# Reordering the per-group steps of the pipelined layer norm and routing pass on the vector and sync queues

A Trainium2 kernel in raw Bass, reviewed for correctness before it was run.

## The reference

~~~python
import numpy as np
import jax
import jax.numpy as jnp
def _softmax(x, axis=-1):
    return jax.nn.softmax(x, axis=axis)
def _gelu(x):
    return jax.nn.gelu(x, approximate=True)
def _silu(x):
    return jax.nn.silu(x)
def _sigmoid(x):
    return jax.nn.sigmoid(x)
def _layernorm(x, axis=-1, eps=1e-05):
    m = jnp.mean(x, axis=axis, keepdims=True)
    v = jnp.var(x, axis=axis, keepdims=True)
    return (x - m) / jnp.sqrt(v + eps)
def _scatter_add(tgt, idx, src, axis=0):
    return tgt.at[idx].add(src)
def _segment_sum(src, seg, n):
    return jax.ops.segment_sum(src, seg, n)
kernel_name = 'mk_prb_d2_jaxref_r8_509bee'
def setup_inputs(seed: int=0):
    np.random.seed(seed)
    _w = jnp.asarray
    def _L0_attn_setup():
        import jax, jax.numpy as jnp
        import numpy as np
        import math
        B, N, D, H = (1, 512, 128, 16)
        HS = D // H
        NEG_INF = -10000.0
        key = jax.random.key(seed)
        k1, k2, k3, k4, k5 = jax.random.split(key, 5)
        return {'encodings': jax.random.normal(k1, (B, N, D), dtype=jnp.float32), 'attn_W': jax.random.normal(k2, (D, 3 * D), dtype=jnp.float32) * 0.02, 'attn_b': jax.random.normal(k3, (3 * D,), dtype=jnp.float32) * 0.02, 'out_W': jax.random.normal(k4, (D, D), dtype=jnp.float32) * 0.02, 'out_b': jax.random.normal(k5, (D,), dtype=jnp.float32) * 0.02}
    _L0_attn_in = _L0_attn_setup()
    def _L0_ffn_setup():
        import jax, jax.numpy as jnp
        import numpy as np
        TOP_K = 2
        key = jax.random.key(seed)
        ks = jax.random.split(key, 6)
        B, T, D, H, E = (4, 256, 128, 512, 8)
        s = 0.02
        return {'x': jax.random.normal(ks[0], (B, T, D), dtype=jnp.float32), 'Wg': jax.random.normal(ks[1], (E, D), dtype=jnp.float32) * s, 'W1': jax.random.normal(ks[2], (E, H, D), dtype=jnp.float32) * s, 'b1': jax.random.normal(ks[3], (E, H), dtype=jnp.float32) * s, 'W2': jax.random.normal(ks[4], (E, D, H), dtype=jnp.float32) * s, 'b2': jax.random.normal(ks[5], (E, D), dtype=jnp.float32) * s}
    _L0_ffn_in = _L0_ffn_setup()
    def _L1_attn_setup():
        import jax, jax.numpy as jnp
        import numpy as np
        DIM = 128
        key = jax.random.key(seed)
        kx, kw = jax.random.split(key)
        x = jax.random.normal(kx, (4, 256, DIM), dtype=jnp.float32)
        W_qkv = jax.random.normal(kw, (3 * DIM, DIM), dtype=jnp.float32) * DIM ** (-0.5)
        return {'x': x, 'W_qkv': W_qkv}
    _L1_attn_in = _L1_attn_setup()
    def _L1_ffn_setup():
        import jax, jax.numpy as jnp
        import numpy as np
        H = 128
        DFF = 512
        E_ROUTED = 7
        TOP_K = 2
        def _swiglu(flat, gate_w, up_w, down_w):
            g = flat @ gate_w.T
            up = flat @ up_w.T
            return jax.nn.silu(g) * up @ down_w.T
        key = jax.random.key(seed)
        ks = jax.random.split(key, 8)
        s = 0.02
        return {'x': jax.random.normal(ks[0], (4, 256, H), jnp.float32), 'shared_up': jax.random.normal(ks[1], (DFF, H), jnp.float32) * s, 'shared_gate': jax.random.normal(ks[2], (DFF, H), jnp.float32) * s, 'shared_down': jax.random.normal(ks[3], (H, DFF), jnp.float32) * s, 'routed_up': jax.random.normal(ks[4], (E_ROUTED, DFF, H), jnp.float32) * s, 'routed_gate': jax.random.normal(ks[5], (E_ROUTED, DFF, H), jnp.float32) * s, 'routed_down': jax.random.normal(ks[6], (E_ROUTED, H, DFF), jnp.float32) * s, 'router_w': jax.random.normal(ks[7], (E_ROUTED, H), jnp.float32) * 0.02}
    _L1_ffn_in = _L1_ffn_setup()
    _d = {'L0_attn_encodings': _L0_attn_in['encodings'], 'L0_attn_attn_W': _L0_attn_in['attn_W'], 'L0_attn_attn_b': _L0_attn_in['attn_b'], 'L0_attn_out_W': _L0_attn_in['out_W'], 'L0_attn_out_b': _L0_attn_in['out_b'], 'L0_ffn_Wg': _L0_ffn_in['Wg'], 'L0_ffn_W1': _L0_ffn_in['W1'], 'L0_ffn_b1': _L0_ffn_in['b1'], 'L0_ffn_W2': _L0_ffn_in['W2'], 'L0_ffn_b2': _L0_ffn_in['b2'], 'L1_attn_W_qkv': _L1_attn_in['W_qkv'], 'L1_ffn_shared_up': _L1_ffn_in['shared_up'], 'L1_ffn_shared_gate': _L1_ffn_in['shared_gate'], 'L1_ffn_shared_down': _L1_ffn_in['shared_down'], 'L1_ffn_routed_up': _L1_ffn_in['routed_up'], 'L1_ffn_routed_gate': _L1_ffn_in['routed_gate'], 'L1_ffn_routed_down': _L1_ffn_in['routed_down'], 'L1_ffn_router_w': _L1_ffn_in['router_w']}
    _x0 = _d['L0_attn_encodings']
    _d['L0_attn_encodings'] = jax.random.normal(jax.random.fold_in(jax.random.key(seed), 1), (32, 256, 128), dtype=_x0.dtype)
    del _x0
    return _d
def reference(L0_attn_encodings, L0_attn_attn_W, L0_attn_attn_b, L0_attn_out_W, L0_attn_out_b, L0_ffn_Wg, L0_ffn_W1, L0_ffn_b1, L0_ffn_W2, L0_ffn_b2, L1_attn_W_qkv, L1_ffn_shared_up, L1_ffn_shared_gate, L1_ffn_shared_down, L1_ffn_routed_up, L1_ffn_routed_gate, L1_ffn_routed_down, L1_ffn_router_w):
    def _L0_attn_ref(encodings, attn_W, attn_b, out_W, out_b):
        import jax, jax.numpy as jnp
        import numpy as np
        import math
        B, N, D, H = (1, 512, 128, 16)
        HS = D // H
        NEG_INF = -10000.0
        b, n, d = encodings.shape
        qkv = encodings @ attn_W + attn_b
        qkv = qkv.reshape(b, n, H, 3 * HS).transpose(0, 2, 1, 3)
        q, k, v = jnp.split(qkv, 3, axis=-1)
        scores = jnp.einsum('bhki,bhqi->bhkq', k, q) / math.sqrt(HS)
        mask = jnp.arange(n)[:, None] <= jnp.arange(n)[None, :]
        scores = jnp.where(mask, scores, jnp.float32(NEG_INF))
        prob = jax.nn.softmax(scores, axis=2)
        combined = jnp.einsum('bhkq,bhkl->bhql', prob, v)
        out = combined.transpose(0, 2, 1, 3).reshape(b, n, d)
        return out @ out_W + out_b
    def _L0_ffn_ref(x, Wg, W1, b1, W2, b2):
        import jax, jax.numpy as jnp
        import numpy as np
        TOP_K = 2
        B, T, D = x.shape
        N = B * T
        xf = x.reshape(N, D)
        logits = jnp.einsum('nd,ed->ne', xf, Wg)
        top_logits, top_idx = jax.lax.top_k(logits, TOP_K)
        top_w = jax.nn.softmax(top_logits, axis=-1)
        h = jax.nn.gelu(jnp.einsum('nd,ehd->neh', xf, W1) + b1[None], approximate=False)
        all_out = jnp.einsum('neh,edh->ned', h, W2) + b2[None]
        selected = jnp.take_along_axis(all_out, top_idx[:, :, None], axis=1)
        out = jnp.sum(selected * top_w[:, :, None], axis=1)
        return out.reshape(B, T, D)
    def _L1_attn_ref(x, W_qkv):
        import jax, jax.numpy as jnp
        import numpy as np
        DIM = 128
        qkv = jnp.einsum('bnd,ed->bne', x, W_qkv)
        B, N, _ = qkv.shape
        qkv = qkv.reshape(B, N, 3, DIM).transpose(2, 0, 1, 3)
        q, k, v = (qkv[0], qkv[1], qkv[2])
        scale = DIM ** (-0.5)
        attn = jnp.einsum('bnd,bmd->bnm', q * scale, k)
        attn = jax.nn.softmax(attn, axis=-1)
        out = jnp.einsum('bnm,bmd->bnd', attn, v)
        return out
    def _L1_ffn_ref(x, shared_up, shared_gate, shared_down, routed_up, routed_gate, routed_down, router_w):
        import jax, jax.numpy as jnp
        import numpy as np
        H = 128
        DFF = 512
        E_ROUTED = 7
        TOP_K = 2
        def _swiglu(flat, gate_w, up_w, down_w):
            g = flat @ gate_w.T
            up = flat @ up_w.T
            return jax.nn.silu(g) * up @ down_w.T
        orig_shape = x.shape
        flat = x.reshape(-1, H)
        out = _swiglu(flat, shared_gate, shared_up, shared_down)
        logits = flat @ router_w.T
        probs = jax.nn.softmax(logits, axis=-1)
        top_vals, top_idx = jax.lax.top_k(probs, TOP_K)
        top_vals = top_vals / (top_vals.sum(-1, keepdims=True) + 1e-09)
        combine = jnp.sum(jax.nn.one_hot(top_idx, E_ROUTED, dtype=flat.dtype) * top_vals[..., None], axis=1)
        routed = jnp.zeros_like(flat)
        for e in range(E_ROUTED):
            eo = _swiglu(flat, routed_gate[e], routed_up[e], routed_down[e])
            routed = routed + combine[:, e:e + 1] * eo
        return (out + routed).reshape(orig_shape)
    x = L0_attn_encodings
    xn = _layernorm(x, axis=-1)
    x = x + _L0_attn_ref(xn, L0_attn_attn_W, L0_attn_attn_b, L0_attn_out_W, L0_attn_out_b) + _L0_ffn_ref(xn, L0_ffn_Wg, L0_ffn_W1, L0_ffn_b1, L0_ffn_W2, L0_ffn_b2)
    xn = _layernorm(x, axis=-1)
    x = x + _L1_attn_ref(xn, L1_attn_W_qkv) + _L1_ffn_ref(xn, L1_ffn_shared_up, L1_ffn_shared_gate, L1_ffn_shared_down, L1_ffn_routed_up, L1_ffn_routed_gate, L1_ffn_routed_down, L1_ffn_router_w)
    return x
_drawn_inputs = setup_inputs
def setup_inputs(seed=0):
    import zlib
    import numpy as np
    out = dict(_drawn_inputs(seed))
    spreads = {}
    factors = {'L0_attn_attn_W': 6.237,
     'L0_attn_attn_b': 8.0,
     'L0_attn_out_W': 5.272,
     'L0_ffn_b1': 8.0,
     'L0_ffn_b2': 3.639,
     'L1_ffn_shared_up': 4.884,
     'L1_ffn_shared_gate': 4.876,
     'L1_ffn_shared_down': 4.838,
     'L1_ffn_routed_up': 6.899,
     'L1_ffn_routed_gate': 6.948,
     'L1_ffn_routed_down': 6.907,
     'L1_ffn_router_w': 8.0}
    for name, (base, spread) in spreads.items():
        noise = np.random.default_rng([zlib.crc32(name.encode()), seed]).standard_normal(out[name].shape)
        drawn = base * np.exp(spread * noise) if base else spread * noise
        out[name] = jnp.asarray(drawn.astype(out[name].dtype))
    for name, factor in factors.items():
        out[name] = (out[name] * factor).astype(out[name].dtype)
    return out
~~~

## The kernel before

This version passed the check below.

Parts that the change does not touch are left out, as marked.

~~~python
from contextlib import ExitStack
import numpy as np
import concourse.bass as bass
from concourse import mybir
from concourse.alu_op_type import AluOpType as ALU
F32 = mybir.dt.float32
F32R = mybir.dt.float32r
BF16 = mybir.dt.bfloat16
I32 = mybir.dt.int32
ACT = mybir.ActivationFunctionType
AX = mybir.AxisListType
P = 128
D = 128
BATCH, SEQ = 32, 256
TOKENS = BATCH * SEQ
TILES = TOKENS // P
GROUP = 4
GROUPS = TILES // GROUP
H, HS = 16, D // 16
HG, HM = 4, 4
HID = 512
CH = HID // P
E0, E1 = 8, 7
TOP = 2
FT = 256
NT0, NT1 = ((TOP * TOKENS + e * (FT - 1)) // FT for e in (E0, E1))
ROWS = FT * (NT0 + 1)
ZEROED = 16 * P
NEG = -1.0e30
EPS = 1e-5
C_ID, C_TRI, C_ONE, C_MB, C_RM, C_SEL, C_REV, C_TB = 0, 128, 256, 384, 512, 516, 1028, 1036
C_ALL = C_TB + NT0
def shape_constants():
    p = np.arange(P)
    c = np.zeros((P, C_ALL), np.float32)
    c[:, C_ID:C_ID + P] = np.eye(P)
    c[:, C_TRI:C_TRI + P] = p[:, None] < p[None, :]
    c[:, C_ONE:C_ONE + P] = 1.0
    c[:, C_MB:C_MB + P] = np.where(p[None, :] > p[:, None], NEG, 0.0)
    c[:, C_RM:C_RM + HM] = (p[:, None] % 32) // HS == np.arange(HM)[None]
    for m in range(HM):
        c[m, C_SEL + m * P:C_SEL + (m + 1) * P] = 1.0
        c[HM + m, C_SEL + m * P:C_SEL + (m + 1) * P] = 1.0
    c[:, C_REV:C_REV + 8] = 8 - np.arange(8)
    c[:, C_TB:C_TB + NT0] = FT * np.arange(NT0)
    return c
class Routing:
    def __init__(self, ctx, nc, name, experts, tiles):
        sb = lambda n, s, d: ctx.enter_context(nc.sbuf_tensor(f"{name}_{n}", s, d))
        self.experts, self.tiles = experts, tiles
        self.weight = [sb(f"weight{k}", [P, TILES], F32) for k in range(TOP)]
        self.slot = [sb(f"slot{k}", [P, TILES], I32) for k in range(TOP)]
        self.expert_of_tile = sb("expert_of_tile", [1, tiles], I32)
def weighted_add(nc, x, tile, got, weight):
    at = x[:, bass.ds(tile, 1), :].squeeze(1)
    return nc.vector.scalar_tensor_tensor(at, got, weight[:, bass.ds(tile, 1)], at, ALU.mult, ALU.add)
def norm_and_route(nc, layer, x, xn, xnT, const, const_bf, gateT, routing, gated_softmax, background,
                   x_in=None, const_loaded=None, const_bf_set=None, results=None):
    E = routing.experts
    ident = const[:, C_ID:C_ID + P]
    with ExitStack() as ctx:
        sb = lambda n, s, d=F32: ctx.enter_context(nc.sbuf_tensor(f"{layer}_{n}", s, d))
        pb = lambda n, s, d=F32: ctx.enter_context(nc.psum_tensor(f"{layer}_{n}", s, d))
        sem = lambda n: ctx.enter_context(nc.semaphore(f"{layer}_{n}"))
        stats = [sb(f"stats{i}", [P, GROUP, 6]) for i in range(2)]
        dmean, mean, var, root, rstd, shift, newton = (
            [sb(f"{n}{i}", [P, GROUP]) for i in range(2)] for n in ("dmean", "mean", "var", "root", "rstd", "shift", "newton"))
        logits = sb("logits", [P, TILES, E])
        score, hot1, hot2, base = (sb(n, [P, TILES, E]) for n in ("score", "hot1", "hot2", "base"))
        hits = sb("hits", [P, TILES, E], BF16)
        top1, top2, first, t1, t2, t3 = (sb(n, [P, TILES]) for n in ("top1", "top2", "first", "t1", "t2", "t3"))
        upto = sb("upto", [P, TILES, E])
        padded_i = sb("padded_i", [P, E], I32)
        total, padded, ends, starts = (sb(n, [P, E]) for n in ("total", "padded", "ends", "starts"))
        passed = sb("passed", [1, routing.tiles, E])
        expert_f = sb("expert_f", [1, routing.tiles])
        xn_now = [sb(f"xn_now{i}", [P, GROUP, P]) for i in range(2)]
        xnT_now = [sb(f"xnT_now{i}", [P, GROUP * P]) for i in range(2)]
        got = [[[sb(f"got{i}_{t}_{k}", [P, D]) for k in range(TOP)] for t in range(GROUP)] for i in range(2)] if results else None
        xn_kept = [sem(f"xn_kept{i}") for i in range(2)]
        xnT_kept = [sem(f"xnT_kept{i}") for i in range(2)]
        group_in = [sem(f"group_in{i}") for i in range(2)]
        turned = [pb(f"turned{i}", [P, GROUP * P]) for i in range(2)]
        logit_ps = [pb(f"logit_ps{i}", [P, GROUP, E]) for i in range(2)]
        within = pb("within", [P, TILES * E])
        in_tile = pb("in_tile", [P, TILES * E])
        half_added, added, moments_ready, stats_ready, xn_ready, turned_ready, xnT_ready = (
            sem(n) for n in ("half_added", "added", "moments_ready", "stats_ready", "xn_ready", "turned_ready", "xnT_ready"))
        logit_ready, logit_read, hits_ready, counts_ready = (sem(n) for n in ("logit_ready", "logit_read", "hits_ready", "counts_ready"))
        exp_asked, exp_ready, chain = (sem(n) for n in ("exp_asked", "exp_ready", "chain"))
        var_ready, root_ready = sem("var_ready"), sem("root_ready")
        block = ctx.enter_context(nc.Block())
        def wait(eng, semaphore, value):
            if not isinstance(value, int) or value > 0:
                eng.wait_ge(semaphore, value)
        def steps(eng, step):
            for g in range(3):
                step(g, g % 2, g // 2, range(g + 1))
            with eng.Fori(0, (GROUPS - 4) // 2) as r:
                step(2 * r + 3, 1, r + 1, range(4))
                step(2 * r + 4, 0, r + 2, range(4))
            for g in range(GROUPS - 1, GROUPS + 3):
                step(g, g % 2, g // 2, range(max(0, g - GROUPS + 1), 4))
        @block.vector
        def _(dve):
            done = [0]
            def chained(ins):
                done[0] += 1
                ins.then_inc(chain, 1)
                dve.wait_ge(chain, done[0])
            def take_group(g, i, turn):
                if results is None:
                    dve.wait_ge(group_in[i], 16 * turn + 16)
                    return
                dve.wait_ge(group_in[i], 16 * TOP * GROUP * turn + 16 * TOP * GROUP)
                for k, after in enumerate((half_added, added)):
                    if k:
                        dve.wait_ge(half_added, g + 1)
                    for t in range(GROUP):
                        last = weighted_add(nc, x, GROUP * g + t, got[i][t][k][:], results[1].weight[k])
                    last.then_inc(after, 1)
                dve.wait_ge(added, g + 1)
            def moments(g, i):
                for t in range(GROUP):
                    last = nc.vector.bn_stats(stats[i][:, t, :], x[:, bass.ds(GROUP * g + t, 1), :].squeeze(1))
                last.then_inc(moments_ready, 1)
                dve.wait_ge(moments_ready, 5 * g + 1)
                m_even, q_even, m_odd, q_odd = (stats[i][:, :, n] for n in (1, 2, 4, 5))
                nc.vector.tensor_tensor(mean[i][:], m_even, m_odd, ALU.add)
                nc.vector.tensor_tensor(dmean[i][:], m_even, m_odd, ALU.subtract).then_inc(moments_ready, 1)
                nc.vector.tensor_tensor(var[i][:], q_even, q_odd, ALU.add).then_inc(moments_ready, 1)
                dve.wait_ge(moments_ready, 5 * g + 3)
                nc.vector.tensor_tensor(dmean[i][:], dmean[i][:], dmean[i][:], ALU.mult).then_inc(moments_ready, 1)
                nc.vector.tensor_scalar(var[i][:], var[i][:], 1.0 / D, EPS, ALU.mult, ALU.add).then_inc(moments_ready, 1)
                dve.wait_ge(moments_ready, 5 * g + 5)
                nc.vector.scalar_tensor_tensor(var[i][:], dmean[i][:], 0.25, var[i][:], ALU.mult, ALU.add).then_inc(var_ready, 1)
            def inverse_root(g, i):
                dve.wait_ge(root_ready, g + 1)
                ops = (lambda: nc.vector.reciprocal(rstd[i][:], root[i][:]),
                       lambda: nc.vector.tensor_tensor(newton[i][:], rstd[i][:], rstd[i][:], ALU.mult),
                       lambda: nc.vector.tensor_tensor(newton[i][:], newton[i][:], var[i][:], ALU.mult),
                       lambda: nc.vector.tensor_scalar(newton[i][:], newton[i][:], -0.5, 1.5, ALU.mult, ALU.add),
                       lambda: nc.vector.tensor_tensor(rstd[i][:], rstd[i][:], newton[i][:], ALU.mult),
                       lambda: nc.vector.scalar_tensor_tensor(shift[i][:], mean[i][:], -0.5, rstd[i][:], ALU.mult, ALU.mult))
                for n, op in enumerate(ops):
                    op().then_inc(stats_ready, 1)
                    if n + 1 < len(ops):
                        dve.wait_ge(stats_ready, 6 * g + n + 1)
            def step(g, i, turn, stages):
                if 0 in stages:
                    take_group(g, i, turn)
                    moments(g, i)
                if 1 in stages:
                    inverse_root(g - 1, 1 - i)
                if 3 in stages:
                    dve.wait_ge(logit_ready, g - 2)
                    nc.vector.tensor_copy(logits[:, bass.ds(GROUP * (g - 3), GROUP), :], logit_ps[1 - i][:]).then_inc(logit_read, 1)
            steps(dve, step)
            if const_loaded is not None:
                dve.wait_ge(*const_loaded)
            dve.wait_ge(logit_read, GROUPS)
            wide = lambda a: a[:].unsqueeze(2).to_broadcast([P, TILES, E])
            rev = const[:, C_REV:C_REV + E].unsqueeze(1).to_broadcast([P, TILES, E])
            for top, hot in ((top1, hot1), (top2, hot2)):
                src = logits if hot is hot1 else base
                chained(nc.vector.reduce_max(top[:], src[:], AX.X))
                chained(nc.vector.tensor_tensor(score[:], src[:], wide(top), ALU.is_ge))
                chained(nc.vector.tensor_tensor(score[:], score[:], rev, ALU.mult))
                chained(nc.vector.reduce_max(first[:], score[:], AX.X))
                chained(nc.vector.tensor_tensor(hot[:], score[:], wide(first), ALU.is_equal))
                if hot is hot1:
                    chained(nc.vector.scalar_tensor_tensor(base[:], hot1[:], -3.0e38, logits[:], ALU.mult, ALU.add))
            nc.vector.tensor_tensor(hits[:], hot1[:], hot2[:], ALU.add).then_inc(hits_ready, 1)
            if gated_softmax:
                chained(nc.vector.tensor_tensor(base[:], logits[:], wide(top1), ALU.subtract))
                nc.vector.tensor_tensor(t1[:], top2[:], top1[:], ALU.subtract).then_inc(exp_asked, 1)
                dve.wait_ge(exp_ready, 1)
                chained(nc.vector.reduce_sum(t2[:], score[:], AX.X))
                chained(nc.vector.reciprocal(t2[:], t2[:]))
                chained(nc.vector.tensor_tensor(t3[:], t1[:], t2[:], ALU.mult))
                chained(nc.vector.tensor_tensor(first[:], t2[:], t3[:], ALU.add))
                chained(nc.vector.tensor_scalar(first[:], first[:], 1e-9, None, ALU.add))
                chained(nc.vector.reciprocal(first[:], first[:]))
                nc.vector.tensor_tensor(routing.weight[0][:], t2[:], first[:], ALU.mult)
                chained(nc.vector.tensor_tensor(routing.weight[1][:], t3[:], first[:], ALU.mult))
            else:
                nc.vector.tensor_tensor(t1[:], top2[:], top1[:], ALU.subtract).then_inc(exp_asked, 1)
                dve.wait_ge(exp_ready, 1)
                chained(nc.vector.tensor_scalar(t2[:], t1[:], 1.0, None, ALU.add))
                chained(nc.vector.reciprocal(routing.weight[0][:], t2[:]))
                chained(nc.vector.tensor_tensor(routing.weight[1][:], t1[:], routing.weight[0][:], ALU.mult))
            dve.wait_ge(counts_ready, 1)
            here = in_tile[:].rearrange("p (t e) -> p t e", e=E)
            before = within[:].rearrange("p (t e) -> p t e", e=E)
            ones = const[:, C_ONE:C_ONE + TILES]
            for e in range(E):
                last = nc.vector.tensor_tensor_scan(upto[:, :, e], ones, here[:, :, e], 0.0, ALU.mult, ALU.add)
            chained(last)
            chained(nc.vector.tensor_scalar(padded_i[:], upto[:, TILES - 1, :], float(FT - 1), None, ALU.add))
            chained(nc.vector.tensor_scalar(padded_i[:], padded_i[:], FT.bit_length() - 1, FT.bit_length() - 1,
                                            ALU.arith_shift_right, ALU.arith_shift_left))
            chained(nc.vector.tensor_copy(padded[:], padded_i[:]))
            chained(nc.vector.tensor_tensor_scan(ends[:], const[:, C_ONE:C_ONE + E], padded[:], 0.0, ALU.mult, ALU.add))
            chained(nc.vector.tensor_tensor(starts[:], ends[:], padded[:], ALU.subtract))
            chained(nc.vector.tensor_tensor(upto[:], upto[:], here, ALU.subtract))
            chained(nc.vector.tensor_tensor(upto[:], upto[:], before, ALU.add))
            chained(nc.vector.tensor_tensor(base[:], upto[:], starts[:].unsqueeze(1).to_broadcast([P, TILES, E]), ALU.add))
            for k, hot in enumerate((hot1, hot2)):
                chained(nc.vector.tensor_tensor(score[:], base[:], hot[:], ALU.mult))
                chained(nc.vector.reduce_sum(first[:], score[:], AX.X))
                chained(nc.vector.tensor_copy(routing.slot[k][:], first[:]))
            n = routing.tiles
            chained(nc.vector.tensor_tensor(
                passed[:], const[0:1, C_TB:C_TB + n].unsqueeze(2).to_broadcast([1, n, E]),
                ends[0:1, :].unsqueeze(1).to_broadcast([1, n, E]), ALU.is_ge))
            chained(nc.vector.reduce_sum(expert_f[:], passed[:], AX.X))
            chained(nc.vector.tensor_scalar(expert_f[:], expert_f[:], float(E - 1), None, ALU.min))
            chained(nc.vector.tensor_copy(routing.expert_of_tile[:], expert_f[:]))
        @block.sync
        def _(sp):
            def step(g, i, turn, stages):
                if 0 in stages and results is None:
                    wait(sp, group_in[i], 16 * turn)
                    sp.dma_start(x[:, bass.ds(GROUP * g, GROUP), :],
                                 x_in[bass.ds(GROUP * P * g, GROUP * P), :].rearrange("(t p) d -> p t d", p=P)).then_inc(group_in[i], 16)
                if 1 in stages:
                    sp.wait_ge(xn_ready, g)
                    sp.dma_start(xn[:, bass.ds(GROUP * (g - 1), GROUP), :], xn_now[1 - i][:]).then_inc(xn_kept[1 - i], 16)
                if 2 in stages:
                    sp.wait_ge(xnT_ready, g - 1)
                    sp.dma_start(xnT[:, bass.ds(GROUP * P * (g - 2), GROUP * P)], xnT_now[i][:]).then_inc(xnT_kept[i], 16)
            steps(sp, step)
            for i in range(2):
                sp.wait_ge(xn_kept[i], 16 * (GROUPS // 2))
                sp.wait_ge(xnT_kept[i], 16 * (GROUPS // 2))
        @block.gpsimd
        def _(pool):
            if results is not None:
                for t in range(TILES):
                    g, i = t // GROUP, t // GROUP % 2
                    if g > 1 and t % GROUP == 0:
                        pool.wait_ge(added, g - 1)
                    for k in range(TOP):
                        at = bass.IndirectOffsetOnAxis(ap=results[1].slot[k][:, t:t + 1], axis=0)
                        nc.gpsimd.indirect_dma_start(got[i][t % GROUP][k][:], None, results[0], at).then_inc(group_in[i], 16)
            background(pool)
        @block.scalar
        def _(act):
            def normalise(g, i, turn):
                act.wait_ge(stats_ready, 6 * g + 6)
                wait(act, turned_ready, g - 1)
                wait(act, xn_kept[i], 16 * turn)
                for t in range(GROUP):
                    last = nc.scalar.activation(xn_now[i][:, t:t + 1, :], x[:, bass.ds(GROUP * g + t, 1), :], ACT.Identity,
                                                bias=shift[i][:, t:t + 1], scale=rstd[i][:, t:t + 1])
                last.then_inc(xn_ready, 1)
            def take_turned(g, i, turn):
                act.wait_ge(turned_ready, g + 1)
                wait(act, logit_ready, g - 1)
                wait(act, xnT_kept[i], 16 * turn)
                nc.scalar.activation(xnT_now[i][:], turned[i][:], ACT.Copy).then_inc(xnT_ready, 1)
            def step(g, i, turn, stages):
                if 0 in stages:
                    act.wait_ge(var_ready, g + 1)
                    wait(act, stats_ready, 6 * (g - 1))
                    nc.scalar.activation(root[i][:], var[i][:], ACT.Sqrt).then_inc(root_ready, 1)
                if 1 in stages:
                    normalise(g - 1, 1 - i, turn - 1 + i)
                if 2 in stages:
                    take_turned(g - 2, i, turn - 1)
            steps(act, step)
            act.wait_ge(exp_asked, 1)
            if gated_softmax:
                nc.scalar.activation(score[:], base[:], ACT.Exp)
            nc.scalar.activation(t1[:], t1[:], ACT.Exp).then_inc(exp_ready, 1)
        @block.tensor
        def _(pe):
            def turn_group(g, i):
                pe.wait_ge(xn_ready, g + 1)
                wait(pe, xnT_ready, g - 1)
                for t in range(GROUP):
                    last = nc.tensor.transpose(turned[i][:, t * P:(t + 1) * P], xn_now[i][:, t, :], ident)
                last.then_inc(turned_ready, 1)
            def score_experts(g, i):
                pe.wait_ge(xnT_ready, g + 1)
                wait(pe, logit_read, g - 1)
                for t in range(GROUP):
                    last = nc.tensor.matmul(logit_ps[i][:, t, :], xnT_now[i][:, t * P:(t + 1) * P], gateT[:, 0:E],
                                            start=(t == 0), stop=(t == GROUP - 1), skip_group_check=True)
                last.then_inc(logit_ready, 1)
            def step(g, i, turn, stages):
                if 1 in stages:
                    turn_group(g - 1, 1 - i)
                if 2 in stages:
                    score_experts(g - 2, i)
            if const_loaded is not None:
                pe.wait_ge(*const_loaded)
            steps(pe, step)
            if const_bf_set is not None:
                pe.wait_ge(const_bf_set, 1)
            pe.wait_ge(hits_ready, 1)
            flat = hits[:].rearrange("p t e -> p (t e)")
            nc.tensor.matmul(within[:], const_bf[:, C_TRI:C_TRI + P], flat, start=True, stop=True)
            nc.tensor.matmul(in_tile[:], const_bf[:, C_ONE:C_ONE + P], flat, start=True, stop=True).then_inc(counts_ready, 1)
START = 16
UNROLL = 6
NY = 3
class Tile:
    def __init__(self, turn, place):
        self.turn, self.place = turn + place // UNROLL, place % UNROLL
    @property
    def i(self):
        return UNROLL * self.turn + self.place
    def back(self, n):
        return Tile(self.turn, self.place - n)
    def loaded(self):
        return START + 32 * self.turn + 32
    def gathered(self):
        return 16 * TOP * (FT // P) * (self.turn + 1)
    def stored(self):
        return START + 16 * (UNROLL // NY) * self.turn + 16 * (self.place // NY + 1)
def over_tiles(eng, first, end, body):
    turns = (end - first) // UNROLL
    if turns > 1:
        with eng.Fori(0, turns) as r:
            for u in range(UNROLL):
                body(Tile(r, first + u))
        first += turns * UNROLL
    for i in range(first, end):
        body(Tile(0, i))
def pack_cols(gated):
    return 3 * HID if gated else 2 * HID + CH + D
def expert_tiles(nc, layer, tiles, const, packs, gated, routed, rows_in, rows_out, routing, x=None, xnT=None, out=None):
    ident = const[:, C_ID:C_ID + P]
    W = pack_cols(gated)
    S = FT // P
    with ExitStack() as ctx:
        sb = lambda n, s, d=F32: ctx.enter_context(nc.sbuf_tensor(f"{layer}_{n}", s, d))
        pb = lambda n, s, d=F32: ctx.enter_context(nc.psum_tensor(f"{layer}_{n}", s, d))
        sem = lambda n: ctx.enter_context(nc.semaphore(f"{layer}_{n}"))
        pack = [sb(f"pack{i}", [P, W]) for i in range(UNROLL if routed else 1)]
        tok = [sb(f"tok{i}", [P, S, D]) for i in range(UNROLL)] if routed else None
        xT = [sb(f"xT{i}", [P, FT]) for i in range(2)]
        hT = [sb(f"hT{i}", [P, CH, FT]) for i in range(2)]
        y = [sb(f"y{i}", [P, S, D]) for i in range(NY)]
        turned = pb("turned", [P, FT])
        silu = [sb(f"silu{i}", [P, 2, FT]) for i in range(2)] if gated else None
        hid_ps = [pb(f"hid_ps{i}", [P, 2, FT]) for i in range(4)]
        y_ps = [pb(f"y_ps{i}", [P, S, D]) for i in range(2)]
        got = [[[sb(f"got{i}_{s}_{k}", [P, D]) for k in range(TOP)] for s in range(S)] for i in range(UNROLL)] if not routed else None
        gathered = [sem(f"gathered{i}") for i in range(UNROLL)] if not routed else None
        half_added, added, written = (sem(n) for n in ("half_added", "added", "written")) if not routed else (None,) * 3
        tile_in = [sem(f"tile_in{i}") for i in range(UNROLL if routed else 1)]
        y_out = [sem(f"y_out{i}") for i in range(NY)] if routed else None
        turned_ready, xT_ready, hid_ready, silu_ready, hT_ready, y_ready, y_kept = (
            sem(n) for n in ("turned_ready", "xT_ready", "hid_ready", "silu_ready", "hT_ready", "y_ready", "y_kept"))
        block = ctx.enter_context(nc.Block())
        wp = lambda j: pack[j] if routed else pack[0]
        @block.sync
        def _(sp):
            def load(tile):
                i, j = tile.i, tile.place
                sp.wait_ge(y_kept, START + i - (UNROLL - 1))
                sp.dma_start(tok[j][:], rows_in[bass.ds(i * FT, FT), :].rearrange("(s p) d -> p s d", p=P)).then_inc(tile_in[j], 16)
                e = sp.value_load(routing.expert_of_tile[0:1, bass.ds(i, 1)], min_val=0, max_val=packs.shape[0] - 1)
                sp.dma_start(pack[j][:], packs[bass.ds(e, 1), :, :].rearrange("e p w -> (e p) w")).then_inc(tile_in[j], 16)
            def store(tile):
                i, j = tile.i, tile.place
                sp.wait_ge(y_kept, START + i + 1)
                sp.dma_start(rows_out[bass.ds(i * FT, FT), :].rearrange("(s p) d -> p s d", p=P), y[j % NY][:]).then_inc(y_out[j % NY], 16)
            if not routed:
                sp.dma_start(pack[0][:], packs[0, :, :]).then_inc(tile_in[0], 16)
                sp.wait_ge(tile_in[0], 16)
                def write(tile):
                    sp.wait_ge(added, tile.i + 1)
                    sp.dma_start(out[bass.ds(tile.i * FT, FT), :].rearrange("(s p) d -> p s d", p=P),
                                 x[:, bass.ds(S * tile.i, S), :]).then_inc(written, 16)
                over_tiles(sp, 0, tiles, write)
                sp.wait_ge(written, 16 * tiles)
# ... lines 380 to 392 left out
        def _(pe):
            def turn(tile):
                i, j = tile.i, tile.place
                pe.wait_ge(tile_in[j], tile.loaded())
# ... lines 397 to 400 left out
            def hidden(tile):
# ... lines 402 to 405 left out
                else:
                    src = xnT[:, bass.ds(i * FT, FT)]
                for half in range(2):
                    if gated:
# ... lines 410 to 435 left out
            def step(tile):
                if routed:
                    turn(tile.back(-1))
                hidden(tile)
                down(tile.back(1))
            if routed:
                turn(Tile(0, 0))
                turn(Tile(0, 1))
            hidden(Tile(0, 0))
            over_tiles(pe, 1, tiles - 1, step)
# ... lines 446 to 470 left out
        def _(dve):
# ... lines 472 to 485 left out
            def take_y(tile):
                i, j = tile.i, tile.place
                dve.wait_ge(y_ready, START + i + 1)
                if not routed:
                    at = x[:, bass.ds(S * i, S), :]
                    nc.vector.tensor_tensor(at, at, y_ps[j % 2][:], ALU.add).then_inc(y_kept, 1)
                    dve.wait_ge(y_kept, START + i + 1)
# ... lines 493 to 511 left out
            def step(tile, last=False):
                if routed and not last:
                    take_turned(tile.back(-1))
                if gated:
# ... lines 516 to 526 left out
        def _(pool):
            for i in range(tiles if not routed else 0):
                if i >= UNROLL:
                    pool.wait_ge(added, i - UNROLL + 1)
                for s in range(S):
                    for k in range(TOP):
                        at = bass.IndirectOffsetOnAxis(ap=routing.slot[k][:, S * i + s:S * i + s + 1], axis=0)
                        nc.gpsimd.indirect_dma_start(got[i % UNROLL][s][k][:], None, rows_out, at).then_inc(gathered[i % UNROLL], 16)
def scatter_of(nc, xn, rows, routing, scattered):
    def scatter(pool, first, end):
        for t in range(first, end):
            for k in range(TOP):
                at = bass.IndirectOffsetOnAxis(ap=routing.slot[k][:, t:t + 1], axis=0)
                nc.gpsimd.indirect_dma_start(rows, at, xn[:, t, :], None).then_inc(scattered, 16)
    def wait_for_all(pool):
        pool.wait_ge(scattered, 16 * TOP * TILES)
    return scatter, wait_for_all
def causal_attention(nc, x, xnT, const, const_bf, w_q, w_k, w_v, b_qk, b_v, w_out, b_out, scatter,
# ... lines 545 to 548 left out
    with ExitStack() as ctx:
        sb = lambda n, s, d=F32: ctx.enter_context(nc.sbuf_tensor(f"att_{n}", s, d))
        pb = lambda n, s, d=F32: ctx.enter_context(nc.psum_tensor(f"att_{n}", s, d))
        sem = lambda n: ctx.enter_context(nc.semaphore(f"att_{n}"))
# ... lines 553 to 601 left out
        def _(pe):
# ... lines 603 to 609 left out
            def project_k(s, p, half):
# ... lines 611 to 614 left out
                last.then_inc(k_filled, 1)
            def bank_left(s, half, stages):
                if "A" in stages:
                    pe.wait_ge(k_biased, 2 * s + 3 + half)
                else:
                    pe.wait_ge(rows_ready, 2 * s - 1 + half)
            def project_v(s, p, stages):
                bank_left(s, 0, stages)
                for t in range(2):
                    last = nc.tensor.matmul(bank_m[0][:, t * D:(t + 1) * D], xT[p][:, t * P:(t + 1) * P], w_v[:],
                                            start=(t == 0), stop=(t == 1), skip_group_check=True)
                last.then_inc(v_filled, 1)
            def scores(s, p, first, end):
                for u in range(first, end):
# ... lines 629 to 637 left out
                    nc.tensor.matmul(bank[:, :, t * P:(t + 1) * P], ident_bf, causal,
                                     start=False, stop=True, skip_group_check=True).then_inc(s_ready, 1)
            def turn_maxima(s, half, stages):
                pe.wait_ge(minus_ready, s + 1)
                if half == 0:
                    pe.wait_ge(v_ready, s + 1)
                else:
                    bank_left(s, 1, stages)
                for g in range(2):
                    for t in range(2):
# ... lines 648 to 702 left out
            def step(t, p, stages):
                a, b, c, d = (t - i for i in range(4))
                A, B, C, D_ = (n in stages for n in "ABCD")
# ... lines 706 to 730 left out
                if B: scores(b, q, 12, 13)
                if B: project_v(b, q, stages)
                if B: scores(b, q, 13, 14)
                if C: shifted(c, p, 3)
# ... lines 735 to 738 left out
                for half in range(2):
                    if B: turn_maxima(b, half, stages)
            pe.wait_ge(constants_set, 1)
            steps(pe, step)
        @block.sync
        def _(sp):
            def load(s, p):
                wait(sp, v_filled, s - 1)
                sp.dma_start(xT[p][:], xnT[:, bass.ds(s * SEQ, SEQ)]).then_inc(xT_in[p], 16)
            for s in range(2):
                load(s, s)
# ... lines 750 to 755 left out
        def _(act):
# ... lines 757 to 781 left out
            def step(t, p, stages):
                a, b, c, d = (t - i for i in range(4))
                A, B, C, D_ = (n in stages for n in "ABCD")
# ... lines 785 to 799 left out
        def _(dve):
# ... lines 801 to 845 left out
            def add_out(s):
# ... lines 847 to 849 left out
                dve.wait_ge(out_taken, s + 1)
                at = x[:, bass.ds(2 * s, 2), :]
                nc.vector.tensor_tensor(at, at, with_bias[:], ALU.add).then_inc(x_added, 1)
            def step(t, p, stages):
                a, b, c, d = (t - i for i in range(4))
                A, B, C, D_ = (n in stages for n in "ABCD")
# ... lines 856 to 905 left out
def attention(nc, x, xnT, const, w_q, w_k, w_v, scatter, scattered_all):
    ident = const[:, C_ID:C_ID + P]
    with ExitStack() as ctx:
        sb = lambda n, s, d=F32: ctx.enter_context(nc.sbuf_tensor(f"att1_{n}", s, d))
        pb = lambda n, s, d=F32: ctx.enter_context(nc.psum_tensor(f"att1_{n}", s, d))
        sem = lambda n: ctx.enter_context(nc.semaphore(f"att1_{n}"))
# ... lines 912 to 939 left out
        def _(pe):
# ... lines 941 to 953 left out
            def scores(s, p):
# ... lines 955 to 959 left out
                last.then_inc(s_ready, 1)
            def turn(s, p):
                pe.wait_ge(probs_ready, 2 * s + 2)
                wait(pe, probsT_ready, s)
# ... lines 964 to 979 left out
            def old(s, p):
                turn(s, p)
                weigh(s, p)
            def both(s, p):
                project(s, p)
                turn(s - 1, 1 - p)
                project_v(s, p)
                scores(s, p)
# ... lines 988 to 990 left out
        def _(sp):
            def load(s, p):
                wait(sp, v_ready, s - 1)
                sp.dma_start(xT[p][:], xnT[:, bass.ds(s * SEQ, SEQ)]).then_inc(xT_in[p], 16)
            for s in range(2):
                load(s, s)
# ... lines 997 to 1030 left out
        def _(dve):
# ... lines 1032 to 1041 left out
            def add_out(s, p):
# ... lines 1043 to 1047 left out
                for t in range(2):
                    at = x[:, bass.ds(2 * s + t, 1), :].squeeze(1)
                    last = nc.vector.scalar_tensor_tensor(at, o_ps[:, t, :], inv[:, t:t + 1], at, ALU.mult, ALU.add)
                last.then_inc(x_added, 1)
# ... lines 1052 to 1065 left out
def program(nc, x_in, constants, gate0, gate1, att0, att1, packs0, packs1, out):
    rows_in, rows_out = (nc.dram_tensor(n, [rows, D], F32, kind="Internal").ap() for n, rows in (("rows_in", ROWS), ("rows_out", FT * NT0)))
    with ExitStack() as ctx:
        def sb(name, shape, dt=F32):
            return ctx.enter_context(nc.sbuf_tensor(name, shape, dt))
# ... lines 1071 to 1075 left out
        const_in, const_bf_set, zero_set, rows_zeroed = (
            ctx.enter_context(nc.semaphore(n)) for n in ("const_in", "const_bf_set", "zero_set", "rows_zeroed"))
        att_in, scattered = ([ctx.enter_context(nc.semaphore(f"{n}{l}")) for l in range(2)] for n in ("att_in", "scattered"))
# ... lines 1079 to 1089 left out
        with ExitStack() as layer:
            parts = [layer.enter_context(nc.sbuf_tensor(f"att0_w{i}", list(a.shape), F32)) for i, a in enumerate(att0)]
            with nc.sbuf_tensor("zero", [P, ZEROED], F32) as zero:
                def prepare(pool):
# ... lines 1094 to 1100 left out
                    pool.wait_ge(rows_zeroed, 16 * (ROWS // ZEROED))
                norm_and_route(nc, "route0", x, xn, xnT, const, const_bf, gates[0], routing[0], False, prepare, x_in=x_in,
                               const_loaded=const_loaded, const_bf_set=const_bf_set)
            causal_attention(nc, x, xnT, const, const_bf, *parts, *scatters[0])
        expert_tiles(nc, "experts0", NT0, const, packs0, False, True, rows_in, rows_out, routing[0])
        with ExitStack() as layer:
            parts = [layer.enter_context(nc.sbuf_tensor(f"att1_w{i}", list(a.shape), F32)) for i, a in enumerate(att1)]
            norm_and_route(nc, "route1", x, xn, xnT, const, const_bf, gates[1], routing[1], True,
                           lambda pool: load_weights(pool, 1, parts, att1), results=(rows_out, routing[0]))
            attention(nc, x, xnT, const, *parts, *scatters[1])
        expert_tiles(nc, "experts1", NT1, const, packs1[0:E1], True, True, rows_in, rows_out, routing[1])
        expert_tiles(nc, "shared", TOKENS // FT, const, packs1[E1:E1 + 1], True, False, None, rows_out, routing[1],
                     x=x, xnT=xnT, out=out)
def kernel(L0_attn_encodings, L0_attn_attn_W, L0_attn_attn_b, L0_attn_out_W, L0_attn_out_b, L0_ffn_Wg, L0_ffn_W1, L0_ffn_b1,
# ... lines 1115 to 1130 left out
    E = E0
# ... lines 1132 to 1143 left out
    ap = {n: nc.dram_tensor(f"in_{n}", a.shape, mybir.dt.from_np(a.dtype), kind="ExternalInput").ap() for n, a in arrays.items()}
    out = nc.dram_tensor("out", [TOKENS, D], F32, kind="ExternalOutput").ap()
    program(nc, ap["x"], ap["constants"], ap["gate0"], ap["gate1"], [ap[f"att0_{i}"] for i in range(len(att0))],
            [ap[f"att1_{i}"] for i in range(len(att1))], ap["packs0"], ap["packs1"], out)
    ran = run_bass_kernel_spmd(nc, [{f"in_{n}": a for n, a in arrays.items()}], core_ids=[0])
    return ran.results[0]["out"].reshape(BATCH, SEQ, D)
~~~

## The change

The layer norm and routing pass streams 16 groups of four token tiles through a software pipeline spread over the engines. The change moves the finishing of group g-1 ahead of the start of group g. On the vector engine `inverse_root(g - 1, 1 - i)` now runs before `moments(g, i)`, so the scale and shift that ScalarE needs are ready sooner. On the sync queue the stores of the finished `xn` and `xnT` groups are issued before the load of the next group of `x`.

~~~diff
--- before.py
+++ after.py
@@ -148,11 +148,12 @@
                         dve.wait_ge(stats_ready, 6 * g + n + 1)
             def step(g, i, turn, stages):
                 if 0 in stages:
                     take_group(g, i, turn)
-                    moments(g, i)
                 if 1 in stages:
                     inverse_root(g - 1, 1 - i)
+                if 0 in stages:
+                    moments(g, i)
                 if 3 in stages:
                     dve.wait_ge(logit_ready, g - 2)
                     nc.vector.tensor_copy(logits[:, bass.ds(GROUP * (g - 3), GROUP), :], logit_ps[1 - i][:]).then_inc(logit_read, 1)
             steps(dve, step)
@@ -218,18 +219,18 @@
             chained(nc.vector.tensor_copy(routing.expert_of_tile[:], expert_f[:]))
         @block.sync
         def _(sp):
             def step(g, i, turn, stages):
-                if 0 in stages and results is None:
-                    wait(sp, group_in[i], 16 * turn)
-                    sp.dma_start(x[:, bass.ds(GROUP * g, GROUP), :],
-                                 x_in[bass.ds(GROUP * P * g, GROUP * P), :].rearrange("(t p) d -> p t d", p=P)).then_inc(group_in[i], 16)
                 if 1 in stages:
                     sp.wait_ge(xn_ready, g)
                     sp.dma_start(xn[:, bass.ds(GROUP * (g - 1), GROUP), :], xn_now[1 - i][:]).then_inc(xn_kept[1 - i], 16)
                 if 2 in stages:
                     sp.wait_ge(xnT_ready, g - 1)
                     sp.dma_start(xnT[:, bass.ds(GROUP * P * (g - 2), GROUP * P)], xnT_now[i][:]).then_inc(xnT_kept[i], 16)
+                if 0 in stages and results is None:
+                    wait(sp, group_in[i], 16 * turn)
+                    sp.dma_start(x[:, bass.ds(GROUP * g, GROUP), :],
+                                 x_in[bass.ds(GROUP * P * g, GROUP * P), :].rearrange("(t p) d -> p t d", p=P)).then_inc(group_in[i], 16)
             steps(sp, step)
             for i in range(2):
                 sp.wait_ge(xn_kept[i], 16 * (GROUPS // 2))
                 sp.wait_ge(xnT_kept[i], 16 * (GROUPS // 2))
~~~

## The check

The check is the build for the chip, then a run in the instruction-level simulator with its race detector on. The run must end, and the outputs must be finite and agree with the reference within bounds. The ways it can end:

A. it passes
B. a data race: two accesses to the same memory (SBUF, PSUM or DRAM) that nothing orders, a PSUM bank conflict among them
C. a semaphore race: a wait that different increments can meet, or an increment or clear that is not ordered with a wait and can change what the wait sees
D. deadlock or hang: instructions wait on each other for ever, whether the build finds the cycle, the simulator stops, or the run times out
E. NaN or inf turns up in an output or on the way
F. wrong values: finite, but they differ from the reference by more than the check allows
G. a read of memory that was never written or still holds another tile's data, or an access out of bounds
H. the build refuses the kernel: no space, an operand or instruction that the hardware rules do not allow, or a check of the builder such as low-precision accumulation
I. the chip stops the program with an error

## The review, before the run

**Least trusted place: the sync queue's new order in layer 0.** There `results is None`, so the only writer of `x` is SP's `sp.dma_start(x[:, bass.ds(GROUP * g, GROUP), :], ...)`. In step g that load now stands behind `sp.wait_ge(xn_ready, g)` and `sp.wait_ge(xnT_ready, g - 1)`. Each engine runs its own stream in order, so the question is whether `xn_ready` can reach g before group g is loaded.

Step 0 has stages `range(1)`.
- SP has no store to do and loads group 0, so `group_in[0]` reaches 16.
- DVE passes `dve.wait_ge(group_in[i], 16 * turn + 16)` and runs `moments(0, 0)`, so `moments_ready` = 5 and `var_ready` = 1.
- ACT passes `act.wait_ge(var_ready, 1)` and runs Sqrt, so `root_ready` = 1.

Step 1 has stages {0, 1}.
- SP first meets `sp.wait_ge(xn_ready, 1)`. The load of group 1 comes later in the same step.
- DVE enters `take_group(1, 1, 0)` and waits for `group_in[1] >= 16`. Only SP's load of group 1 raises it, and it stands at 0. `inverse_root(0, 0)` comes after this wait, so `stats_ready` stays 0.
- ACT takes stage 0 first and waits for `var_ready >= 2`. That needs `moments(1, 1)`, which needs group 1. `normalise(0, ...)`, the only thing that raises `xn_ready` to 1, comes after it and also needs `stats_ready >= 6`.
- PE stands in `turn_group(0, 0)` at `pe.wait_ge(xn_ready, 1)`.

The cycle is closed: SP waits for ACT's `xn_ready`, ACT waits for DVE's `var_ready`, and DVE waits for SP's `group_in[1]`. The final values are `group_in[0]` = 16, `group_in[1]` = 0, `var_ready` = 1, `root_ready` = 1, `stats_ready` = 0 and `xn_ready` = 0.

Pool's `prepare` only sets up constants and weights and zeroes rows, so it raises none of these. No other code loads `x_in`. The old order broke the cycle because SP issued load 1 before waiting for group 0's `xn`. The Trainium skill's page Debugging Trainium Hangs names such an unsatisfiable set of waits as a usual kernel-level cause.

Calling `inverse_root(g - 1)` before `take_group(g)` would not save it either, because ACT's step 1 asks for `var_ready >= 2` before it normalises group 0.

**The vector reorder by itself is sound.**
- `inverse_root(g-1)` waits for `root_ready >= g`. ACT's step g-1 supplies that from `moments(g-1)`, so there is no new cycle.
- `moments(g)` writes `mean[i]`, `dmean[i]`, `var[i]` and `stats[i]`, while `inverse_root(g-1)` uses parity `1 - i`, so the buffers are disjoint.
- The last read of `mean[i]` was the shift of group g-2. The waits on `stats_ready` inside `inverse_root(g-1)` now cover it before `moments(g)` rewrites it.
- ACT's `root[i]` is guarded by `wait(act, stats_ready, 6 * (g - 1))`, unchanged.
- `moments_ready` still rises by 5, `var_ready` by 1 and `stats_ready` by 6 per group, matching the waits.

**Layer 1.** SP issues no load there, since `results` is set. The gathers come from Pool, paced by `added`, so SP's reorder has no effect in that pass.

**Other matters.** The stores still read `xn_now[1 - i]` and `xnT_now[i]` behind `xn_ready` and `xnT_ready`, and reuse is held by `xn_kept` and `xnT_kept`. No shape, dtype, PSUM bank or arithmetic changes. Only group 0 of layer 0 gets as far as its statistics, so no output value is reached.

Chances: A 2%, B 1%, C 1%, D 94%, E 0.5%, F 0.5%, G 0.5%, H 0.5%, I 0%.

Forecast: D

## The result

The version deadlocked.

~~~text
DeadlockException: Deadlock detected!
simulate(): machine quiescent with 42 timeline(s) still parked — deadlock:
  core 0 I-470: parked on SemWait { wait: SyncWait { sync_type: semaphore, id: 118, ant_name: Some("route0_xn_ready"), wait_mode: sem_ge_imm, wait_value: Some(1), wait_reg: None }, receive_overhead_ns: 0 }
  core 0 I-610: parked on SemWait { wait: SyncWait { sync_type: semaphore, id: 128, ant_name: Some("route0_var_ready"), wait_mode: sem_ge_imm, wait_value: Some(2), wait_reg: None }, receive_overhead_ns: 8 }
  core 0 I-612: parked on DeviceAcquire { device: Engine { engine: Activation, component: WAIT_STAGE }, role: OTHER, parts: DeviceParts { mask: 65535, mode: 0 } }
  core 0 I-613: parked on DeviceAcquire { device: Engine { engine: Activation, component: WAIT_STAGE }, role: OTHER, parts: DeviceParts { mask: 65535, mode: 0 } }
  core 0 I-614: parked on DeviceAcquire { device: Engine { engine: Activation, component: WAIT_STAGE }, role: OTHER, parts: DeviceParts { mask: 65535, mode: 0 } }
  core 0 I-615: parked on DeviceAcquire { device: Engine { engine: Activation, component: WAIT_STAGE }, role: OTHER, parts: DeviceParts { mask: 65535, mode: 0 } }
  core 0 I-617: parked on DeviceAcquire { device: Engine { engine: Activation, component: WAIT_STAGE }, role: OTHER, parts: DeviceParts { mask: 65535, mode: 0 } }
  core 0 I-786: parked on DeviceAcquire { device: Engine { engine: PE, component: WAIT_STAGE }, role: OTHER, parts: DeviceParts { mask: 65535, mode: 0 } }
  core 0 I-786: parked on SemWait { wait: SyncWait { sync_type: semaphore, id: 118, ant_name: Some("route0_xn_ready"), wait_mode: sem_ge_imm, wait_value: Some(1), wait_reg: None }, receive_overhead_ns: 29 }
  core 0 I-787: parked on DeviceAcquire { device: Engine { engine: PE, component: WAIT_STAGE }, role: OTHER, parts: DeviceParts { mask: 65535, mode: 0 } }
  core 0 I-788: parked on DeviceAcquire { device: Engine { engine: PE, component: WAIT_STAGE }, role: OTHER, parts: DeviceParts { mask: 65535, mode: 0 } }
  core 0 I-789: parked on DeviceAcquire { device: Engine { engine: PE, component: WAIT_STAGE }, role: OTHER, parts: DeviceParts { mask: 65535, mode: 0 } }
  core 0 I-791: parked on DeviceAcquire { device: Engine { engine: PE, component: WAIT_STAGE }, role: OTHER, parts: DeviceParts { mask: 65535, mode: 0 } }
  core 0 I-792: parked on DeviceAcquire { device: Engine { engine: PE, component: WAIT_STAGE }, role: OTHER, parts: DeviceParts { mask: 65535, mode: 0 } }
[cut]
~~~

## The repair

A later version passed the same check. Against the failing version:

~~~diff
--- before.py
+++ after.py
@@ -220,29 +220,36 @@
         @block.sync
         def _(sp):
             def step(g, i, turn, stages):
                 if 1 in stages:
                     sp.wait_ge(xn_ready, g)
                     sp.dma_start(xn[:, bass.ds(GROUP * (g - 1), GROUP), :], xn_now[1 - i][:]).then_inc(xn_kept[1 - i], 16)
                 if 2 in stages:
                     sp.wait_ge(xnT_ready, g - 1)
                     sp.dma_start(xnT[:, bass.ds(GROUP * P * (g - 2), GROUP * P)], xnT_now[i][:]).then_inc(xnT_kept[i], 16)
-                if 0 in stages and results is None:
-                    wait(sp, group_in[i], 16 * turn)
-                    sp.dma_start(x[:, bass.ds(GROUP * g, GROUP), :],
-                                 x_in[bass.ds(GROUP * P * g, GROUP * P), :].rearrange("(t p) d -> p t d", p=P)).then_inc(group_in[i], 16)
             steps(sp, step)
             for i in range(2):
                 sp.wait_ge(xn_kept[i], 16 * (GROUPS // 2))
                 sp.wait_ge(xnT_kept[i], 16 * (GROUPS // 2))
         @block.gpsimd
         def _(pool):
-            if results is not None:
+            def load_group(turn, i):
+                wait(pool, group_in[i], 16 * turn)
+                g = 2 * turn + i
+                pool.dma_start(x[:, bass.ds(GROUP * g, GROUP), :],
+                               x_in[bass.ds(GROUP * P * g, GROUP * P), :].rearrange("(t p) d -> p t d", p=P)).then_inc(group_in[i], 16)
+            if results is None:
+                for i in range(2):
+                    load_group(0, i)
+                with pool.Fori(1, GROUPS // 2) as turn:
+                    for i in range(2):
+                        load_group(turn, i)
+            else:
                 for t in range(TILES):
                     g, i = t // GROUP, t // GROUP % 2
                     if g > 1 and t % GROUP == 0:
                         pool.wait_ge(added, g - 1)
                     for k in range(TOP):
                         at = bass.IndirectOffsetOnAxis(ap=results[1].slot[k][:, t:t + 1], axis=0)
                         nc.gpsimd.indirect_dma_start(got[i][t % GROUP][k][:], None, results[0], at).then_inc(group_in[i], 16)
             background(pool)
         @block.scalar
~~~

## Which parts matter

Each of these was run through the same check:

- only the part of the repair at lines 229 to 232 (from `if 0 in stages and results is None:`) of the failing version: deadlocked, as before
- only the part of the repair at lines 239 to 239 (from `if results is not None:`) of the failing version: failed with a data race ("RaceCondition: Single-core race (core 0) / WRITE(x) without proper synchronization with prior op WRITE(x) that updates route0_group_in0 to 16, but this WRITE only waited on route0_group_in0 >= 0. Both are SDMA packets (numbered per (queue, engine) ring, over the whole run, in the order their producers registered them): prior is packets on HWDGE queue of SP (qSPDynamicHW) engines 0,1,2,3,4,5,6,7,8,9,10,11,12,13,14,15 (#3 on engine 0); current is packets on SWDGE queue 0 (qPoolDynamic) engines 0,1,2,3,4,5,6,7,8,9,10,11,12,13,14,15 (#0 on engine 0): differe")

## Why

The fault is the new place of the `x` load in SP's `step`. Group g's load now stands after `sp.wait_ge(xn_ready, g)` and `sp.wait_ge(xnT_ready, g - 1)`. In layer 0 that load is the only thing that raises `group_in`.

Step 0 has stage 0 only. SP loads group 0, DVE runs `moments(0, 0)`, `var_ready` becomes 1, and ACT's Sqrt raises `root_ready` to 1.

Step 1 has stages 0 and 1. The code order on each queue is as follows.

- **SP:** `sp.wait_ge(xn_ready, 1)`, then the store of `xn` group 0, then the load of group 1 with `.then_inc(group_in[1], 16)`.
- **DVE:** `take_group(1, 1, 0)`, which waits for `group_in[1]` to reach 16, then `inverse_root(0, 0)`, then `moments(1, 1)`, which raises `var_ready` to 2.
- **ACT:** `act.wait_ge(var_ready, 2)`, then the Sqrt of group 1, then `normalise(0, ...)`, whose last activation raises `xn_ready` to 1.

SP waits for ACT's `xn_ready`. That increment stands behind ACT's own wait for DVE's `var_ready` = 2. DVE's increment stands behind its wait for `group_in[1]`, and that increment stands behind SP's wait. The cycle is closed.

The message agrees. Only SP and PE wait on `xn_ready`. I-786 shows PE, so I-470, parked on value 1, is SP's wait. I-610 is parked on `route0_var_ready` at value 2, which only ACT waits for. I-612 to I-615 and I-617 queue behind it on the Activation engine. DVE's wait does not appear in the printed part, so that edge rests on the code.

The pipeline needs group g loaded before group g-1 is normalised, because ACT asks for `var_ready` of g first. The old SP order respected this.

The repair moves the load from SP to Pool. `load_group` waits only on `group_in[i]`, its own earlier load of that parity, and never on `xn_ready` or `xnT_ready`. The loads of groups 0 and 1 are issued at once, so DVE's wait in step 1 can be met. Each group fills its own slice of `x`, so running ahead overwrites nothing. This removes the cycle itself and does not merely silence the check.

The part runs show that both halves are needed.

- **Removing the SP load alone deadlocked.** By the code this is a simpler stall, since nothing then raises `group_in[0]`. Its message is not printed, so that is not confirmed.
- **Adding the Pool loads alone raced.** SP and Pool both wrote group 0 of `x`. Pool's first wait has value 0, which `wait` skips, hence "only waited on route0_group_in0 >= 0". The race stopped that run, so it does not show whether the deadlock had gone.

DVE's reorder, `inverse_root(g - 1, 1 - i)` before `moments(g, i)`, is not the cause. It stays in the repaired version, which passed. It also could not have broken the cycle, as `take_group` still precedes both.

By the code, a smaller repair would put SP's load back at the head of its `step` and keep the DVE reorder. It is not run. The evidence does not settle whether moving the load to Pool was needed for any reason beyond breaking the cycle.

## On a chip

Yes: the cycle is made of semaphore waits in the instruction streams, so a chip would park the same engines and the run would end in an execution timeout. This rests on the code and on the Trainium skill's page Debugging Trainium Hangs, which lists an unsatisfiable set of semaphore waits as a cause of hangs; the kernel was not run on a chip.

## The review in hindsight

The review named the fault and the letter. The deciding step was to walk step 1 queue by queue and set each increment behind the wait that precedes it: "SP waits for ACT's `xn_ready`, ACT waits for DVE's `var_ready`, and DVE waits for SP's `group_in[1]`." Its predicted stopping values, `xn_ready` still 0 and `var_ready` at 1, fit the printed waits for 1 and 2.

It also cleared the DVE reorder separately, which the repaired version confirms by keeping that reorder and passing. Its remark that calling `inverse_root(g - 1)` before `take_group(g)` would not help is sound by the code, since ACT asks for `var_ready >= 2` before it normalises group 0; that variant is not run.

The flat statement "No other code loads `x_in`" reaches into lines left out of the print. The cycle needs less: that nothing else raises `group_in[1]`, which is local to `norm_and_route`, and that function is printed in full. The run that only removed SP's load, which deadlocked, is consistent with both. No flaw that bears on the forecast shows.

## What to carry to other kernels

When a load is moved behind a store on the same in-order queue, list the waits that now precede the load and ask whether any of them needs the data it brings, directly or because the increment stands behind another wait on its own queue. Here group 0's `xn` does not use group 1's data, but ACT waits for group 1's `var_ready` before it normalises group 0. Walk the first steps of the pipeline, where nothing is loaded ahead: here the second step already closed the cycle. When a load moves to another queue, remove it from the old one in the same change, since leaving both raced and leaving neither deadlocked.
